# A change to a kernel

A Trainium2 kernel in raw Bass. Each change is traced through the code before it is run; then its result is given, and at the end why.

## The inputs

From the reference program:

~~~python
kernel_name = 'mk_flamingo_gated_d1_seqx_r2_4f3292'
~~~

The reference program's inputs, by name, type and shape:

~~~text
x: float32 [4, 1024, 1024]
ctx_2048: float32 [4, 1024, 1024]
g_xattn: float32 [1]
g_ffn: float32 [1]
L0_xattn_w: float32 [1024]
L0_xattn_u: float32 [1024]
L0_ffn_W0: float32 [4096, 1024]
L0_ffn_bias0: float32 [4096]
L0_ffn_W1: float32 [1024, 4096]
L0_ffn_bias1: float32 [1024]
~~~

## The kernel

This version passes the check below. Parts that the changes do not touch are left out, as marked.

~~~python
from contextlib import ExitStack
import numpy as np
import concourse.bass as bass
from concourse import mybir
ALU = mybir.AluOpType
ACT = mybir.ActivationFunctionType
F32 = mybir.dt.float32
F16 = mybir.dt.float16
P = 128
B, L, H, N = 4, 1024, 1024, 4096
CB = H // P
TILES = L // P
HALF = 512
HT = HALF // P
UNITS = 2 * CB
NB = N // P
Q = 4
STEPS = NB // Q
GROUPS1 = 2 * NB
GROUPS = GROUPS1 + 2 * CB
SLOTS = 4 * NB
BANKS = 3
RING1, RING2 = 5, 3
EPS = 1e-5
W_SCALE = 1024.0
U_MAX = 88.0
SEED = 1e-30
QUARTER = HALF // 2
FIRST = 3 * CB
LAST = FIRST + (B - 1) * UNITS
def chunk(n):
    ch, c = divmod(n, CB)
    if ch < 2:
        return 0, 0, QUARTER * ch, QUARTER, c
    return (ch - 1) // 2, (ch - 1) % 2, 0, HALF, c
LAG = 25
EARLY = ([(0, nb) for nb in range(LAG)] + [(1, nb) for nb in range(12)] +
         [x for j in range(NB - LAG) for x in ((0, LAG + j), (1, 12 + 2 * j), (1, 13 + 2 * j))] +
         [(1, nb) for nb in range(12 + 2 * (NB - LAG), NB)])
AT = {x: i for i, x in enumerate(EARLY)}
EXTRA = len(EARLY) - NB
UNIT_SLOT = {}
ADD_SLOT = {}
LN1_SLOT = {}
MEAN_SLOT = {}
VAR_AFTER, DEV_AFTER, SCALE_AFTER = 6, 8, 11
KEY_SLOT = {}
SECOND, THIRD = LAG, len(EARLY)
# ... lines 49 to 64 left out
        at, n, T = EXTRA + SLOTS * b, FIRST + UNITS * b, TILES * (b + 1)
# ... lines 66 to 77 left out
def at_slots(slot_of):
    return {k: [n for n in slot_of if slot_of[n] == k] for k in set(slot_of.values())}
UNITS_AT, KEYS_AT, ADDS_AT = at_slots(UNIT_SLOT), at_slots(KEY_SLOT), at_slots(ADD_SLOT)
LN1_AT = {k: T for T, k in LN1_SLOT.items()}
MEAN_AT = {k: half for half, k in MEAN_SLOT.items()}
VAR_AT = {k + VAR_AFTER: half for half, k in MEAN_SLOT.items()}
DEV_AT = {k + DEV_AFTER: half for half, k in MEAN_SLOT.items()}
CENTRE_AT = {k + 1 + i: (half, i) for half, k in MEAN_SLOT.items() for i in range(CB // 2)}
SCALE_AT = {k + SCALE_AFTER + i: (half, i) for half, k in MEAN_SLOT.items() for i in range(CB // 2)}
WITH_UNIT = ((0, 1), (2,), (3, 4), (5,), (6, 7), (8,), (9, 10), (11,))
BEHIND = (12, 13, 14)
PREP_SLOT = {15 + j: 1 + 2 * j for j in range(LAG - 15)}
PREP_SLOT.update({LAG + j: 34 + 3 * j for j in range(NB - LAG)})
PREP_AT = {k: g for g, k in PREP_SLOT.items()}
STORE_ORDER = (0, 1, 2, 3, 6, 8, 9, 7, 10, 11, 12, 13, 14, 4, 5, 24, 16, 17, 18, 19, 20, 21, 22, 23, 15, 25, 26,
               27, 28, 29, 30, 31)
STORE_POS = {g: i for i, g in enumerate(STORE_ORDER)}
STORE_POS.update({g: g for g in range(NB, 2 * NB)})
STORE_AT = {3 + 19 * i // 10: g for i, g in enumerate(STORE_ORDER)}
def group_of(b, k):
    if k < GROUPS1:
        return EXTRA + GROUPS * b + k
    return EXTRA + GROUPS * b + GROUPS1 + (k - GROUPS1) // Q if k % Q == Q - 1 else None
def ring_slot(g):
    if g < NB:
        return g % RING1, g // RING1
    slot = (g - NB) % RING2
    return slot, (g - NB) // RING2 + len(range(slot, NB, RING1))
def build(nc, x, xT, vT, consts, wrow, w0, w1, out):
    x2_dram = nc.dram_tensor("x2_dram", (B, CB, P, 2, HALF), F32).ap()
    x2_view = x2_dram.rearrange("b (h c) p u t -> b c u p h t", h=2)
    norms_dram = nc.dram_tensor("norms_dram", (2 * B, HT, P, 2), F32).ap()
    var_dram = nc.dram_tensor("var_dram", (2 * B, 2, HALF), F32).ap()
    parts_dram = nc.dram_tensor("parts_dram", (2 * STEPS, P, 2 * Q * 1024), F16).ap()
    with ExitStack() as ctx:
        def sb(name, shape, dt=F32):
            return ctx.enter_context(nc.sbuf_tensor(name, shape, dt))
        def ps(name, shape, dt=F32):
            return ctx.enter_context(nc.psum_tensor(name, shape, dt))
        def sem(name):
            return ctx.enter_context(nc.semaphore(name))
        def sems(name, n=2):
            return [sem(f"{name}{i}") for i in range(n)]
        share = sb("share", [P, P])
        ident, ident16 = sb("ident", [P, P]), sb("ident16", [P, P], F16)
        small = sb("small", [P, 2 + 3 * CB + NB + B * CB])
        gates, w_, u_ = small[:, 0:2], small[:, 2:2 + CB], small[:, 2 + CB:2 + 2 * CB]
        b0, b1 = small[:, 2 + 2 * CB:2 + 2 * CB + NB], small[:, 2 + 2 * CB + NB:2 + 3 * CB + NB]
        v0 = small[:, 2 + 3 * CB + NB:].rearrange("p (b c) -> p b c", b=B)
        tg = sb("tg", [P, 2])
        power, negt = sb("power", [P, 1]), sb("negt", [P, TILES])
        wn, decay = sb("wn", [P, CB]), sb("decay", [P, CB])
        wp, uu, bonus, shift = sb("wp", [P, CB]), sb("uu", [P, CB]), sb("bonus", [P, CB]), sb("shift", [P, 2, CB])
        grow = sb("grow", [P, H])
        xin = sb("xin", [P, HT, H])
        norms = [xin[:, 2 + i, :].rearrange("p (t k) -> p t k", k=2) for i in range(2)]
        ramp = grow[:, 0:HALF]
        stats, mv, rstd = sb("stats", [P, 2, 2, 6]), sb("mv", [P, 2, 2, 2]), sb("rstd", [P, 2, 2, 2])
        offset = sb("offset", [P, HT])
        xh = sb("xh", [P, H], F16)
        total = sb("total", [P, 2, HALF])
        squares = xh[:, :].bitcast(F32)
        xhs = [xh[:, :], total[:, 0, :].bitcast(F16)]
        tokens = sb("tokens", [P, 2, HT])
        V = sb("V", [P, 2, HALF])
        V4 = V[:, :, :].rearrange("p k (i t) -> p (k i) t", i=2)
        S = sb("S", [P, 2, 2, HALF + 1])
        seeds, state = sb("seeds", [P, B, CB, 2]), sb("state", [P, CB, 2])
        X2 = sb("X2", [P, UNITS, HALF])
        XT = sb("XT", [P, CB, L], F16)
        DT = sb("DT", [P, NB, L], F16)
        stage = sb("stage", [P, RING2, 1024])
        W = sb("W", [P, 2, 2, Q, 1024], F16)
        e16 = sb("e16", [P, 2, HALF], F16)
        xo = sb("xo", [P, 2, L])
        X2h = X2[:, :, :].bitcast(F16)
        ring = [stage[:, i, :] for i in range(RING2)] + [xo[:, i, :] for i in range(2)]
        accs = ps("accs", [P, BANKS, HALF])
        acc = [accs[:, i, :] for i in range(BANKS)]
        front = [ps(f"front{i}", [P, 2, HALF]) for i in range(2)]
        back = ps("back", [P, CB, P], F16)
        s_const, s_wrow = sem("s_const"), sem("s_wrow")
        s_pool0, s_dve0, s_act0 = (sem(f"s_{n}") for n in ("pool0", "dve0", "act0"))
        x_landed, v4_landed, v_landed = sems("x_landed", HT), sems("v4_landed", 4), sems("v_landed")
        xT_landed = sems("xT_landed", 8)
        x2_stored, xo_landed, out_stored = sems("x2_stored"), sems("xo_landed"), sems("out_stored")
        wst_landed, w_landed, w_stored = sems("wst_landed", RING1), sems("w_landed"), sems("w_stored", 8)
        bn_done, mv_done, ve_done, rstd_done = (sems(n) for n in ("bn_done", "mv_done", "ve_done", "rstd_done"))
        offset_done, xn_done, xn_ready, xh_ready = (
            sem(n) for n in ("offset_done", "xn_done", "xn_ready", "xh_ready"))
        norms_stored, norms_landed, ramp_ready = sems("norms_stored"), sems("norms_landed"), sem("ramp_ready")
        kc_done, ks_done, k_ready = sem("kc_done"), sem("ks_done"), sem("k_ready")
        kt_done, e_ready, y_done, x2_done = (sem(n) for n in ("kt_done", "e_ready", "y_done", "x2_done"))
        seeded, ev_done, q_done, p_done, den_done, num_done, rec_done, saved = (
            sem(n) for n in ("seeded", "ev_done", "q_done", "p_done", "den_done", "num_done", "rec_done", "saved"))
        x2t_done, xt_done, xt_copied = sem("x2t_done"), sem("xt_done"), sem("xt_copied")
        sum_done, mean_done, centred, squared, added, var_done, dev_ready, dev_done, scaled = (
            sem(n) for n in ("sum_done", "mean_done", "centred", "squared", "added", "var_done", "dev_ready",
                             "dev_done", "scaled"))
        var_stored, var_landed, dev_stored, dev_landed = (
            sem(n) for n in ("var_stored", "var_landed", "dev_stored", "dev_landed"))
        hi_done, ws_done, lo_done = sem("hi_done"), sem("ws_done"), sem("lo_done")
        mm_done, acc_drained, out_added = sem("mm_done"), sem("acc_drained"), sem("out_added")
        block = ctx.enter_context(nc.Block())
        def unit_banks(n):
            if n >= 2 * CB:
                pair = front[n % 2]
                return pair[:, 0, :], pair[:, 1, :]
            bank = front[n % 4 // 2 if n >= CB else 0][:, n % 2, :]
            return bank[:, 0:QUARTER], bank[:, QUARTER:]
        def token_banks(T):
            if T == 0:
                return accs[:, 0:2, :]
            return front[(1, 0, 1)[T - 1] if T < HT else T % 2][:, :, :]
        def piece(g, part):
            if g >= NB:
                return W[:, (g // Q) % 2, part, g % Q:g % Q + 1, :]
            i = g if g < LAG else 8 + g - LAG
            if i < 4:
                return X2h[:, CB + 2 * i + part:CB + 2 * i + part + 1, :]
            if i < 6:
                at = 4 * (i - 4) + 2 * part
                return XT[:, at:at + 2, HALF:]
            if 8 <= i < 16:
                return W[:, (i - 8) // Q, part, i % Q:i % Q + 1, :]
            if 16 <= i < 24:
                at = 4 * (i - 16) + 2 * part
                return DT[:, at:at + 2, HALF:]
            at = 8 * {6: 1, 7: 2, 24: 3}[i] + 4 * part
            return DT[:, at:at + 4, QUARTER:HALF]
        def piece_block(g, part, c):
            ap = piece(g, part)
            per = CB // ap.shape[1]
            return ap[:, c // per, P * (c % per):P * (c % per + 1)]
        def stored(engine, g):
            engine.wait_ge(w_stored[STORE_POS[g] % 8], 32 * (STORE_POS[g] // 8 + 1))
        def parts_to_w(engine, s):
            engine.dma_start(W[:, s % 2, :, :, :].rearrange("p a q n -> p (a q n)"), parts_dram[s])\
                .then_inc(w_landed[s % 2], 16)
        @block.sync
        def _(sp):
            def load_x(T):
                half, slot = T // HT, T % HT if T < TILES else T % 2
                if HT <= T < TILES + 2:
                    sp.wait_ge(kt_done, CB * (1 if T < HT + 2 else 2 if T < TILES else 3))
                if T >= TILES + 2:
                    sp.wait_ge(bn_done[0], 2 * (T - 1))
                sp.dma_start(xin[:, slot, :], x[T]).then_inc(x_landed[slot], 16)
            def store_norms(T):
                sp.wait_ge(rstd_done[0], T + 1)
                sp.dma_start(norms_dram[T // HT, T % HT], mv[:, 0, T % 2, :]).then_inc(norms_stored[T % 2], 16)
            def load_norms(half):
                for i in range(2):
                    sp.wait_ge(norms_stored[i], 16 * (half - 1) * HT // 2)
                if half >= 4:
                    sp.wait_ge(k_ready, CB * (half - 3))
                else:
                    sp.wait_ge(kt_done, FIRST)
                row = norms_dram[half:half + 1].rearrange("o a p k -> o (a p k)")
                sp.dma_start(xin[:, 2 + half % 2, :], row.to_broadcast([P, 2 * HALF])).then_inc(norms_landed[half % 2], 16)
            def load_v(n):
                b, h, off, w, c = chunk(n)
                if n < 2 * CB:
                    if n >= 4:
                        sp.wait_ge(ev_done, n - 3)
                    sp.dma_start(V4[:, n % 4, :], vT[b, c][:, off:off + w]).then_inc(v4_landed[n % 4], 16)
                else:
                    sp.wait_ge(ev_done, max(n - 1, 2 * CB))
                    sp.dma_start(V[:, n % 2, :], vT[b, CB * h + c]).then_inc(v_landed[n % 2], 16)
            def load_xT(n):
                b, h, off, w, c = chunk(n)
                if n >= 8:
                    sp.wait_ge(x2_done, n - 7)
                if n // CB == 2:
                    sp.wait_ge(mm_done, AT[1, c // 2] + 1)
# ... lines 253 to 261 left out
            def store_x2(n):
                b, h, _, _, c = chunk(n)
                i = CB * h + c
                sp.wait_ge(x2_done, n + 1)
                sp.dma_start(x2_dram[b, i // 2], X2[:, i - 1:i + 1, :]).then_inc(x2_stored[b % 2], 16)
            def load_piece(g):
                slot, n = ring_slot(g)
                if n:
                    sp.wait_ge(lo_done, NB if g < NB + RING2 and g >= NB else g - (RING1 if g < NB else RING2) + 1)
                src = w0[g] if g < NB else w1[g - NB]
                sp.dma_start(ring[slot], src).then_inc(wst_landed[slot], 16)
            def store_piece(g):
                pos = STORE_POS[g]
                sp.wait_ge(lo_done, g + 1)
                if pos >= 8:
                    sp.wait_ge(w_stored[pos % 8], 32 * (pos // 8))
                to = parts_dram[g // Q].rearrange("p (a q n) -> p a q n", a=2, q=Q)[:, :, g % Q, :]
                hi, lo = piece(g, 0), piece(g, 1)
                for part, ap in enumerate((hi, lo)):
                    sp.dma_start(to[:, part, :].rearrange("p (k n) -> p k n", k=ap.shape[1]), ap)\
                        .then_inc(w_stored[pos % 8], 16)
            def load_parts(s, groups):
                sp.wait_ge(mm_done, groups)
                parts_to_w(sp, s)
            def load_xo(b, s):
                if b or s >= 2:
                    sp.wait_ge(out_stored[s % 2], 16 * (HT * b + s // 2))
                sp.wait_ge(x2_stored[b % 2], 16 * CB * (b // 2 + 1))
                if b == 0 and s < 2:
                    sp.wait_ge(lo_done, NB)
                sp.dma_start(xo[:, s % 2, :].rearrange("p (h t) -> p h t", h=2), x2_view[b, s // 2, s % 2])\
                    .then_inc(xo_landed[s % 2], 16)
            def store_out(b, s):
                sp.wait_ge(out_added, 2 * CB * b + 2 * (s + 1))
                sp.dma_start(out[b, s], xo[:, s % 2, :]).then_inc(out_stored[s % 2], 16)
# ... lines 297 to 319 left out
            for b in range(B):
                for k in range(0 if b else -EXTRA, SLOTS):
                    K = EXTRA + SLOTS * b + k
# ... lines 323 to 366 left out
                    if K - 1 in LN1_AT and LN1_AT[K - 1] >= TILES:
                        T = LN1_AT[K - 1]
# ... lines 369 to 373 left out
                    if K - 1 in VAR_AT:
                        half = VAR_AT[K - 1]
                        sp.wait_ge(dev_ready, half - 1)
                        sp.dma_start(var_dram[half, 0:1], total[0:1, half % 2, :]).then_inc(var_stored, 16)
                        sp.wait_ge(var_stored, 16 * (half - 1))
                        sp.dma_start(tokens[:, 0, :], var_dram[half, 0].rearrange("(p k) -> p k", p=P))\
# ... lines 380 to 416 left out
        def _(pool):
            nc.gpsimd.memset(ident[:, :], 0.0).then_inc(s_pool0, 1)
            nc.gpsimd.memset(power[:, :], -0.5).then_inc(s_pool0, 1)
            nc.gpsimd.memset(share[:, :], 1.0 / H).then_inc(s_pool0, 1)
            nc.gpsimd.iota(negt[:, :], [[-P, TILES]], base=0, channel_multiplier=-1,
                           allow_small_or_imprecise_dtypes=True).then_inc(s_pool0, 1)
            nc.gpsimd.memset(seeds[:, :, :, :], SEED).then_inc(s_pool0, 1)
            pool.wait_ge(s_pool0, 5)
            nc.gpsimd.affine_select(out=ident[:, :], in_=ident[:, :], compare_op=ALU.not_equal, fill=1.0,
                                    base=0, pattern=[[-1, P]], channel_multiplier=1).then_inc(s_pool0, 1)
            pool.wait_ge(s_pool0, 6)
            nc.gpsimd.tensor_copy(ident16[:, :], ident[:, :]).then_inc(s_pool0, 1)
            pool.wait_ge(s_const, 16)
            nc.gpsimd.tensor_tensor(seeds[:, :, :, 0], seeds[:, :, :, 1], v0, ALU.mult).then_inc(s_pool0, 1)
            pool.wait_ge(s_pool0, 8)
            def seed(n):
                b, h, off, _, c = chunk(n)
                if h or off:
                    pool.wait_ge(saved, CB * (b + n // CB - 1 if b == 0 else b + 1) + c + 1)
                nc.gpsimd.tensor_copy(S[:, n % 2, :, 0], state[:, c, :] if h or off else seeds[:, b, c, :])\
                    .then_inc(seeded, 1)
            def rstd_of(i, T):
                pool.wait_ge(ve_done[i], T + 1)
                to = mv[:, 0, T % 2, 1:2] if i == 0 and T >= TILES else rstd[:, i, T % 2, 1:2]
                nc.gpsimd.tensor_tensor(to, rstd[:, i, T % 2, 0:1], power[:, :], ALU.pow)\
                    .then_inc(rstd_done[i], 1)
            def residual(n):
                pool.wait_ge(y_done, n + 1)
                pool.wait_ge(xT_landed[n % 8], 16 * (n // 8 + 1))
                b, h, off, w, c = chunk(n)
                slot = X2[:, CB * h + c, off:off + w]
                nc.gpsimd.tensor_tensor(slot, slot, S[:, n % 2, 1, 0:w], ALU.add).then_inc(x2_done, 1)
                half = 2 * b + h
                if n >= FIRST and c:
                    pool.wait_ge(x2_done, n + 1)
                    if c == 1 and half >= 4:
                        pool.wait_ge(scaled, CB * (half - 3))
                    if c > 1:
                        pool.wait_ge(sum_done, (CB - 1) * (half - 2) + c - 1)
                    nc.gpsimd.tensor_tensor(total[:, half % 2, :], X2[:, CB * h + c - 1, :] if c == 1 else
                                            total[:, half % 2, :], slot, ALU.add).then_inc(sum_done, 1)
                if h == 0:
                    if n >= CB:
                        pool.wait_ge(seeded, n + 1 if b == 0 else n - CB + 1)
                    nc.gpsimd.tensor_copy(state[:, c, :], S[:, n % 2, :, w]).then_inc(saved, 1)
                if n + 2 < LAST:
                    pool.wait_ge(x2_done, n + 1)
                    seed(n + 2)
            def lo_piece(g):
                pool.wait_ge(ws_done, g + 1)
                hi, lo = piece(g, 0), piece(g, 1)
                staged = ring[ring_slot(g)[0]].rearrange("p (k n) -> p k n", k=hi.shape[1])
                nc.gpsimd.tensor_tensor(lo, staged, hi, ALU.subtract).then_inc(lo_done, 1)
            def deviation(half):
                pool.wait_ge(var_landed, 16 * (half - 1))
                if half > 2:
                    pool.wait_ge(dev_stored, 16 * (half - 2))
                nc.gpsimd.tensor_tensor(tokens[:, 1, :], tokens[:, 0, :], power[:, :].to_broadcast([P, HT]), ALU.pow)\
                    .then_inc(dev_done, 1)
# ... lines 476 to 490 left out
            for b in range(B):
                for k in range(0 if b else -EXTRA, SLOTS):
                    K = EXTRA + SLOTS * b + k
# ... lines 494 to 504 left out
                    if K == LN1_SLOT[TILES]:
                        pool.wait_ge(xn_ready, TILES)
                        nc.gpsimd.iota(ramp, [[-1, HALF]], base=0, channel_multiplier=0,
                                       allow_small_or_imprecise_dtypes=True).then_inc(ramp_ready, 1)
                    for n in ADDS_AT.get(K, ()):
                        residual(n)
                    if K in DEV_AT:
                        deviation(DEV_AT[K])
                    if K in PREP_AT:
                        lo_piece(PREP_AT[K])
                    if b == 0 and GROUPS1 - Q <= k < GROUPS1:
                        lo_piece(NB + k - GROUPS1 + Q)
                    if b == 0 and GROUPS1 <= k < SLOTS - 2 * Q and k % (2 * Q) < Q:
                        lo_piece(NB + Q * ((k - GROUPS1) // (2 * Q) + 1) + k % Q)
        @block.scalar
        def _(act):
            act.dma_start(small[:, :], consts).then_inc(s_const, 16)
            act.wait_ge(s_const, 16)
            act.wait_ge(s_dve0, 2)
            nc.scalar.activation(tg[:, :], gates, ACT.Tanh).then_inc(s_act0, 1)
            nc.scalar.activation(decay[:, :], wn[:, :], ACT.Exp).then_inc(s_act0, 1)
            act.wait_ge(s_dve0, 4)
            nc.scalar.activation(bonus[:, :], uu[:, :], ACT.Exp).then_inc(s_act0, 1)
            def norm_x(T):
                act.wait_ge(offset_done, T + 1)
                row = xin[:, T, :]
                nc.scalar.activation(row, row, ACT.Identity, bias=offset[:, T:T + 1],
                                     scale=rstd[:, 0, T % 2, 1:2]).then_inc(xn_done, 1)
            def exps(n):
                b, h, _, _, c = chunk(n)
                if b == 0:
                    act.wait_ge(kt_done, n + 1)
                else:
                    act.wait_ge(k_ready, n - FIRST + 1)
                if n == 0:
                    act.wait_ge(s_dve0, 6)
                lack = 1 if b and h else 0
                bank = unit_banks(n)[0]
                nc.scalar.activation(bank, bank, ACT.Exp, bias=shift[:, lack, c:c + 1]).then_inc(e_ready, 1)
            def copy_xt(T):
                act.wait_ge(xt_done, T + 1)
                tile = T
                if T == HT:
                    stored(act, 4)
                    stored(act, 5)
                nc.scalar.activation(XT[:, :, P * tile:P * (tile + 1)], back[:, :, :], ACT.Copy)\
                    .then_inc(xt_copied, 1)
            def square(half, c):
                act.wait_ge(centred, CB * (half - 2) + c + 1)
                if half > 2 or c >= 2:
                    act.wait_ge(added, CB * (half - 2) + c - 1)
                nc.scalar.activation(front[1][:, c % 2, :], X2[:, CB * (half % 2) + c, :], ACT.Square)\
                    .then_inc(squared, 1)
            def load_parts(s, groups):
                act.wait_ge(mm_done, groups)
                parts_to_w(act, s)
            def hi_piece(g):
                s = g // Q
                slot, n = ring_slot(g)
                act.wait_ge(wst_landed[slot], 16 * (n + 1))
                if LAG <= g < NB:
                    act.wait_ge(mm_done, AT[1, g - LAG + 8] + 1)
                    stored(act, g - LAG + 8)
                elif s >= STEPS:
                    v = s - STEPS
                    act.wait_ge(mm_done, EXTRA + (GROUPS1 - Q * (2 - v) + Q if v < 2 else GROUPS1 + 2 * (v - 1)))
                    if v >= 2:
                        stored(act, g - 2 * Q)
                hi = piece(g, 0)
                staged = ring[slot].rearrange("p (k n) -> p k n", k=hi.shape[1])
                nc.scalar.activation(hi, staged, ACT.Copy, scale=W_SCALE).then_inc(hi_done, 1)
                act.wait_ge(hi_done, g + 1)
                nc.scalar.activation(ring[slot], ring[slot], ACT.Copy, scale=W_SCALE).then_inc(ws_done, 1)
            def gelu_early(m):
                quarter, nb = EARLY[m]
                act.wait_ge(mm_done, m + 1)
                if quarter and nb in (8, 16, 24):
                    stored(act, {8: 6, 16: 7, 24: 24}[nb])
                nc.scalar.activation(DT[:, nb, QUARTER * quarter:QUARTER * (quarter + 1)],
                                     acc[m % BANKS][:, 0:QUARTER], ACT.Gelu,
                                     bias=b0[:, nb:nb + 1], scale=1.0 / W_SCALE).then_inc(acc_drained, 1)
            def gelu(b, k):
                m = EXTRA + GROUPS * b + k
                half, nb = divmod(k, NB) if b == 0 else (k % 2, k // 2)
                act.wait_ge(mm_done, m + 1)
                nc.scalar.activation(DT[:, nb, HALF * half:HALF * (half + 1)], acc[m % BANKS], ACT.Gelu,
                                     bias=b0[:, nb:nb + 1], scale=1.0 / W_SCALE).then_inc(acc_drained, 1)
            def round_e(b, g):
                m = EXTRA + GROUPS * b + GROUPS1 + g
                act.wait_ge(mm_done, m + 1)
                if b or g >= 2:
                    act.wait_ge(out_added, 2 * CB * b + g - 1)
                nc.scalar.activation(e16[:, g % 2, :], acc[m % BANKS], ACT.Identity,
                                     bias=b1[:, g // 2:g // 2 + 1], scale=1.0 / W_SCALE).then_inc(acc_drained, 1)
            for T in range(2):
                norm_x(T)
# ... lines 601 to 611 left out
            for b in range(B):
                for k in range(0 if b else -EXTRA, SLOTS):
                    K = EXTRA + SLOTS * b + k
                    if (b, k) in ((0, NB), (1, 0)):
                        for slot in range(8):
                            act.wait_ge(w_stored[slot], 32 * (NB // 8) * (b + 1))
                    if b == 0 and NB <= k < 2 * NB - Q and k % Q == 0:
                        load_parts((k - NB) // Q + 1, EXTRA + k)
# ... lines 620 to 647 left out
        def _(dve):
# ... lines 649 to 663 left out
            def stats_x(T):
                slot = T % HT if T < TILES else T % 2
                dve.wait_ge(x_landed[slot], 16 * (T // HT + 1) if T < TILES else 16 * ((T - TILES) // 2 + 3))
                stats_of(0, T, [xin[:, slot, 0:HALF], xin[:, slot, HALF:H]], xn_done)
            def offset_x(T):
                dve.wait_ge(rstd_done[0], T + 1)
                nc.vector.tensor_scalar(offset[:, T:T + 1], mv[:, 0, T % 2, 0:1], rstd[:, 0, T % 2, 1:2], -1.0,
                                        ALU.mult, ALU.mult).then_inc(offset_done, 1)
            def norm_x(T):
                dve.wait_ge(rstd_done[0], T + 1)
                row = xin[:, T % HT, :]
                nc.vector.tensor_scalar(row, row, mv[:, 0, T % 2, 0:1], rstd[:, 0, T % 2, 1:2],
                                        ALU.subtract, ALU.mult).then_inc(xn_done, 1)
            def lessen_x(T):
                row = xin[:, T % HT, :]
                dve.wait_ge(xn_done, T + 1)
                if T == 0:
                    dve.wait_ge(s_pool0, 7)
                    dve.wait_ge(s_wrow, 16)
                    nc.vector.tensor_scalar(grow[:, :], grow[:, :], 0.0, None, ALU.max).then_inc(s_dve0, 1)
                    dve.wait_ge(s_dve0, 7)
                nc.vector.scalar_tensor_tensor(row, grow[:, :], negt[:, T % TILES:T % TILES + 1], row,
                                               ALU.mult, ALU.add).then_inc(xn_ready, 1)
            def stats_x2(T):
                dve.wait_ge(x2t_done, T + 1)
                rows = token_banks(T)
                stats_of(1, T, [rows[:, 0, :], rows[:, 1, :]], xh_ready)
            def norm_x2(T):
                dve.wait_ge(rstd_done[1], T + 1)
                if T >= 2:
                    dve.wait_ge(xt_done, T - 1)
                nc.vector.tensor_scalar(xhs[T % 2], token_banks(T).rearrange("p h c -> p (h c)"),
                                        mv[:, 1, T % 2, 0:1], rstd[:, 1, T % 2, 1:2],
                                        ALU.subtract, ALU.mult).then_inc(xh_ready, 1)
            def keys(n):
                b, h, _, _, c = chunk(n)
                half, i = 2 * b + h, CB * h + c
                E = unit_banks(n)[0]
                m, r = norms[half % 2][:, :, 0], norms[half % 2][:, :, 1]
                if i == 0:
                    if b == 1:
                        dve.wait_ge(xh_ready, TILES)
                    else:
                        dve.wait_ge(dev_ready, 2 * (b - 1))
                    dve.wait_ge(ramp_ready, 1)
                else:
                    dve.wait_ge(y_done, n - 1)
                dve.wait_ge(xT_landed[n % 8], 16 * (n // 8 + 1))
                dve.wait_ge(norms_landed[half % 2], 16 * (half // 2))
                at = n - FIRST + 1
                nc.vector.tensor_tensor(E, X2[:, i, :], m, ALU.subtract).then_inc(kc_done, 1)
                dve.wait_ge(kc_done, at)
                nc.vector.tensor_tensor(E, E, r, ALU.mult).then_inc(ks_done, 1)
                dve.wait_ge(ks_done, at)
                nc.vector.scalar_tensor_tensor(E, ramp, wp[:, c:c + 1], E, ALU.mult, ALU.add).then_inc(k_ready, 1)
            def unit(n):
                j, w, c = n % 2, chunk(n)[3], n % CB
                E, EV = unit_banks(n)
                S_p, S_q = S[:, j, 0, :], S[:, j, 1, :]
                if n < 2 * CB:
                    values = V4[:, n % 4, :]
                    dve.wait_ge(v4_landed[n % 4], 16 * (n // 4 + 1))
                else:
                    values = V[:, j, :]
                    dve.wait_ge(v_landed[j], 16 * ((n - 2 * CB) // 2 + 1))
                dve.wait_ge(e_ready, n + 1)
                nc.vector.tensor_tensor(EV, E, values, ALU.mult).then_inc(ev_done, 1)
                dve.wait_ge(seeded, n + 1)
                nc.vector.tensor_tensor_scan(S_q[:, 1:w + 1], decay[:, c:c + 1].to_broadcast([P, w]), E,
                                             S_q[:, 0:1], ALU.mult, ALU.add).then_inc(q_done, 1)
                dve.wait_ge(ev_done, n + 1)
                nc.vector.tensor_tensor_scan(S_p[:, 1:w + 1], decay[:, c:c + 1].to_broadcast([P, w]), EV,
                                             S_p[:, 0:1], ALU.mult, ALU.add).then_inc(p_done, 1)
                dve.wait_ge(q_done, n + 1)
                nc.vector.scalar_tensor_tensor(E, E, bonus[:, c:c + 1], S_q[:, 0:w], ALU.mult, ALU.add)\
                    .then_inc(den_done, 1)
                dve.wait_ge(p_done, n + 1)
                nc.vector.scalar_tensor_tensor(EV, EV, bonus[:, c:c + 1], S_p[:, 0:w], ALU.mult, ALU.add)\
                    .then_inc(num_done, 1)
                dve.wait_ge(den_done, n + 1)
                nc.vector.reciprocal(S_q[:, 0:w], E).then_inc(rec_done, 1)
                dve.wait_ge(num_done, n + 1)
                dve.wait_ge(rec_done, n + 1)
                nc.vector.scalar_tensor_tensor(S_q[:, 0:w], EV, tg[:, 0:1], S_q[:, 0:w],
                                               ALU.mult, ALU.mult).then_inc(y_done, 1)
            def centre(half, c):
                b = half // 2
                slot = X2[:, CB * (half % 2) + c, :]
                if c == 0:
                    dve.wait_ge(mean_done, half - 1)
                    dve.wait_ge(x2_stored[b % 2], 16 * CB * (b // 2 + 1))
                nc.vector.tensor_tensor(slot, slot, front[0][:, 0, :], ALU.subtract).then_inc(centred, 1)
            def add_square(half, c):
                dve.wait_ge(squared, CB * (half - 2) + c + 1)
                if c == 0:
                    if half > 2:
                        dve.wait_ge(var_done, half - 2)
                    nc.vector.tensor_copy(squares, front[1][:, 0, :]).then_inc(added, 1)
                else:
                    dve.wait_ge(added, CB * (half - 2) + c)
                    nc.vector.tensor_tensor(squares, squares, front[1][:, c % 2, :], ALU.add).then_inc(added, 1)
            def variance(half):
                dve.wait_ge(var_done, half - 1)
                nc.vector.tensor_scalar(total[:, half % 2, :], front[0][:, 1, :], EPS, None, ALU.add)\
                    .then_inc(dev_ready, 1)
            def scale(half, c):
                b, h = divmod(half, 2)
                if c == 0:
                    dve.wait_ge(dev_landed, 16 * (half - 1))
                    dve.wait_ge(mm_done, EXTRA + GROUPS * (b - 1) + GROUPS1)
                nc.vector.tensor_tensor(XT[:, c, HALF * h:HALF * (h + 1)], X2[:, CB * h + c, :],
                                        total[:, h, :], ALU.mult).then_inc(scaled, 1)
            def add_out(b, g):
                s, half = divmod(g, 2)
                dve.wait_ge(acc_drained, EXTRA + GROUPS * b + GROUPS1 + g + 1)
                dve.wait_ge(xo_landed[s % 2], 16 * (HT * b + s // 2 + 1))
                o = xo[:, s % 2, HALF * half:HALF * (half + 1)]
                nc.vector.scalar_tensor_tensor(o, e16[:, half, :], tg[:, 1:2], o, ALU.mult, ALU.add)\
                    .then_inc(out_added, 1)
            dve.wait_ge(s_pool0, 7)
            stats_x(0)
            dve.wait_ge(s_const, 16)
            nc.vector.tensor_scalar(wp[:, :], w_, 0.0, None, ALU.max).then_inc(s_dve0, 1)
            nc.vector.tensor_scalar(wn[:, :], w_, 0.0, None, ALU.min).then_inc(s_dve0, 1)
            dve.wait_ge(s_dve0, 2)
            nc.vector.tensor_tensor(uu[:, :], u_, wp[:, :], ALU.add).then_inc(s_dve0, 1)
            dve.wait_ge(s_dve0, 3)
            nc.vector.tensor_scalar(uu[:, :], uu[:, :], U_MAX, None, ALU.min).then_inc(s_dve0, 1)
            dve.wait_ge(s_dve0, 4)
            nc.vector.tensor_scalar(shift[:, 0, :], uu[:, :], 0.0, -0.5, ALU.max, ALU.mult).then_inc(s_dve0, 1)
            dve.wait_ge(s_dve0, 5)
            nc.vector.scalar_tensor_tensor(shift[:, 1, :], wp[:, :], float(-HALF), shift[:, 0, :],
                                           ALU.mult, ALU.add).then_inc(s_dve0, 1)
            offset_x(0)
            stats_x(1)
            lessen_x(0)
            offset_x(1)
            lessen_x(1)
            dve.wait_ge(s_act0, 3)
            for n in range(CB):
                unit(n)
            stats_x(2)
            stats_x2(0)
            offset_x(2)
            stats_x2(1)
            norm_x2(0)
            stats_x(3)
            norm_x2(1)
            lessen_x(2)
            offset_x(3)
            lessen_x(3)
            for b in range(B):
                for k in range(0 if b else -EXTRA, SLOTS):
                    K = EXTRA + SLOTS * b + k
                    if K == SECOND:
                        stats_x(4)
# ... lines 820 to 851 left out
                    if K in SCALE_AT:
                        half, i = SCALE_AT[K]
                        scale(half, 2 * i)
                        scale(half, 2 * i + 1)
                    if k > GROUPS1 and k % Q == 1 and k >= GROUPS1 + Q:
                        add_out(b, (k - GROUPS1) // Q - 1)
                    if b and k == 1:
                        add_out(b - 1, 2 * CB - 1)
            add_out(B - 1, 2 * CB - 1)
        @block.tensor
        def _(pe):
            def transpose_piece(n, T):
                c, j = n % CB, T % 2 if n < 2 * CB else T % HT
                bank = unit_banks(n)[0]
                return nc.tensor.transpose(bank[:, P * j:P * (j + 1)], xin[:, T % HT, P * c:P * (c + 1)], ident[:, :])
            def unit(n):
                ch, c = divmod(n, CB)
                tiles = ((0, 1), (2, 3), range(HT, TILES))[ch]
                if c == 0:
                    pe.wait_ge(xn_ready, tiles[-1] + 1)
                if ch == 1 and c in (2, 3):
                    pe.wait_ge(xh_ready, 2)
                elif ch == 1 and c >= 4:
                    pe.wait_ge(y_done, n - 3)
                elif ch == 2 and c < 2:
                    pe.wait_ge(xh_ready, 3 + c)
                else:
                    pe.wait_ge(y_done, n - 1)
                for T in tiles:
                    mm = transpose_piece(n, T)
                mm.then_inc(kt_done, 1)
            def token_piece(T, c):
                return nc.tensor.transpose(token_banks(T)[:, c // HT, P * (c % HT):P * (c % HT + 1)],
                                           X2[:, CB * (T // HT) + c, P * (T % HT):P * (T % HT + 1)], ident[:, :])
            def tokens_x2(T):
                ready = (2 if T < HT else 3) * CB
                pe.wait_ge(x2_done, ready)
                pe.wait_ge(y_done, ready)
                pe.wait_ge(xh_ready, T - 1)
                for c in range(CB):
                    mm = token_piece(T, c)
                mm.then_inc(x2t_done, 1)
            def channels_x2(T):
                pe.wait_ge(xh_ready, T + 1)
                if T:
                    pe.wait_ge(xt_copied, T)
                for c in range(CB):
                    mm = nc.tensor.transpose(back[:, c, :], xhs[T % 2][:, P * c:P * (c + 1)], ident16[:, :])
                mm.then_inc(xt_done, 1)
            def means(half):
                pe.wait_ge(sum_done, (CB - 1) * (half - 1))
                pe.wait_ge(y_done, FIRST + UNITS * (half // 2))
                if half % 2:
                    pe.wait_ge(dev_ready, half - 2)
                nc.tensor.matmul(front[0][:, 0, :], share[:, :], total[:, half % 2, :], start=True, stop=True)\
                    .then_inc(mean_done, 1)
            def variances(half):
                pe.wait_ge(added, CB * (half - 1))
                nc.tensor.matmul(front[0][:, 1, :], share[:, :], squares, start=True, stop=True)\
                    .then_inc(var_done, 1)
            def group_early(m):
                quarter, nb = EARLY[m]
                pe.wait_ge(lo_done, nb + 1)
                if m >= BANKS:
                    pe.wait_ge(acc_drained, m - BANKS + 1)
                for c in range(CB):
                    for part in range(2):
                        mm = nc.tensor.matmul(acc[m % BANKS][:, 0:QUARTER], piece_block(nb, part, c),
                                              XT[:, c, QUARTER * quarter:QUARTER * (quarter + 1)],
                                              start=(c == 0 and part == 0), stop=(c == CB - 1 and part == 1))
                mm.then_inc(mm_done, 1)
            def group1(b, k):
                m = EXTRA + GROUPS * b + k
                if b == 0:
                    half, nb = divmod(k, NB)
                    if nb % Q == 0:
                        pe.wait_ge(w_landed[(nb // Q) % 2], 16 * (nb // Q // 2 + 1))
                else:
                    nb, half = divmod(k, 2)
                    if k % (2 * Q) == 0:
                        pe.wait_ge(w_landed[(nb // Q) % 2], 16 * (Q + CB * (b - 1) + nb // Q // 2 + 1))
                if m >= BANKS:
                    pe.wait_ge(acc_drained, m - BANKS + 1)
                for c in range(CB):
                    for part in range(2):
# ... lines 937 to 940 left out
            def quarter2(b, k):
# ... lines 942 to 944 left out
                if b == 0 and half == 0:
                    pe.wait_ge(lo_done, NB + Q * s + q + 1)
                if b and half == 0 and q == 0:
                    pe.wait_ge(w_landed[s % 2], 16 * (Q + CB * (b - 1) + Q + s // 2 + 1))
                if q == 0:
                    pe.wait_ge(acc_drained, m - BANKS + 1)
                if g == 0 and q == Q - 1:
                    pe.wait_ge(acc_drained, EXTRA + GROUPS * b + GROUPS1)
                for c in range(CB):
                    nb = CB * q + c
                    for part in range(2):
                        mm = nc.tensor.matmul(acc[m % BANKS], W[:, s % 2, part, q, P * c:P * (c + 1)],
                                              DT[:, nb, HALF * half:HALF * (half + 1)],
                                              start=(nb == 0 and part == 0), stop=(nb == NB - 1 and part == 1))
                if q == Q - 1:
                    mm.then_inc(mm_done, 1)
            pe.wait_ge(s_pool0, 7)
            for T in range(2):
                pe.wait_ge(xn_ready, T + 1)
                for n in range(2):
                    mm = transpose_piece(n, T)
                    if T == 1:
                        mm.then_inc(kt_done, 1)
            for n in range(2, CB + 2):
                if n < CB:
                    unit(n)
                c = n - 2
                pe.wait_ge(x2_done, c + 1)
                for T in range(2):
                    mm = token_piece(T, c)
                    if c == CB - 1:
                        mm.then_inc(x2t_done, 1)
            for T in range(2):
                channels_x2(T)
            for b in range(B):
                for k in range(0 if b else -EXTRA, SLOTS):
                    K = EXTRA + SLOTS * b + k
                    for n in UNITS_AT.get(K, ()):
                        if n < FIRST:
                            unit(n)
                    if K == SECOND:
                        tokens_x2(2)
# ... lines 987 to 999 left out
                    if k == 0 and b:
                        pe.wait_ge(scaled, UNITS * b)
                    if K in (0, SECOND, THIRD):
                        pe.wait_ge(xt_copied, {0: 2, SECOND: HT, THIRD: TILES}[K])
                    if K < len(EARLY):
                        group_early(K)
# ... lines 1006 to 1009 left out
def kernel(x, ctx_2048, g_xattn, g_ffn, L0_xattn_w, L0_xattn_u, L0_ffn_W0, L0_ffn_bias0, L0_ffn_W1,
# ... lines 1011 to 1013 left out
    def blocks(v, n):
        return np.asarray(v).reshape(n, P).T
    def units(v):
        return np.asarray(v).reshape(B, 2, HALF, CB, P).transpose(0, 1, 3, 4, 2).reshape(B, UNITS, P, HALF)
# ... lines 1018 to 1032 left out
    args = {n: nc.dram_tensor(f"{n}_in", a.shape, mybir.dt.from_np(a.dtype), kind="ExternalInput").ap()
            for n, a in arrays.items()}
    out = nc.dram_tensor("out", (B, CB, P, L), F32, kind="ExternalOutput").ap()
# ... lines 1036 to 1039 left out
~~~

## The check

Each version is built for the chip and then run in the instruction-level simulator with its race detector on. The run must end, and the outputs must be finite and agree with the reference within bounds. A version can fail by a data race, a semaphore race, a deadlock, NaN or inf, wrong values, a read of memory that it has not written, or a refusal by the build. The simulator fills memory that was never written with NaN and refuses most reads of bytes that still belong to an earlier tile.

## Change 1, to the kernel above

~~~diff
--- before.py
+++ after.py
@@ -139,6 +139,8 @@
         squares = xh[:, :].bitcast(F32)
         xhs = [xh[:, :], total[:, 0, :].bitcast(F16)]
         tokens = sb("tokens", [P, 2, HT])
+        EA = total[:, 0, :].rearrange("p (j t) -> p j t", j=2)
+        EVA = total[:, 1, :].rearrange("p (j t) -> p j t", j=2)
         V = sb("V", [P, 2, HALF])
         V4 = V[:, :, :].rearrange("p k (i t) -> p (k i) t", i=2)
         S = sb("S", [P, 2, 2, HALF + 1])
@@ -150,6 +152,8 @@
         W = sb("W", [P, 2, 2, Q, 1024], F16)
         e16 = sb("e16", [P, 2, HALF], F16)
         xo = sb("xo", [P, 2, L])
+        lower, upper = e16[:, :, :].rearrange("p h t -> p (h t)").bitcast(F32), squares
+        diag = [(lower if c < 4 else upper)[:, P * (c % 4):P * (c % 4 + 1)] for c in range(CB)]
         X2h = X2[:, :, :].bitcast(F16)
         ring = [stage[:, i, :] for i in range(RING2)] + [xo[:, i, :] for i in range(2)]
         accs = ps("accs", [P, BANKS, HALF])
@@ -158,6 +162,7 @@
         back = ps("back", [P, CB, P], F16)
         s_const, s_wrow = sem("s_const"), sem("s_wrow")
         s_pool0, s_dve0, s_act0 = (sem(f"s_{n}") for n in ("pool0", "dve0", "act0"))
+        diag_done, dmm_done, nmm_done = sem("diag_done"), sem("dmm_done"), sem("nmm_done")
         x_landed, v4_landed, v_landed = sems("x_landed", HT), sems("v4_landed", 4), sems("v_landed")
         xT_landed = sems("xT_landed", 8)
         x2_stored, xo_landed, out_stored = sems("x2_stored"), sems("xo_landed"), sems("out_stored")
@@ -183,7 +188,12 @@
             if n >= 2 * CB:
                 pair = front[n % 2]
                 return pair[:, 0, :], pair[:, 1, :]
-            bank = front[n % 4 // 2 if n >= CB else 0][:, n % 2, :]
+            if n < CB:
+                return (back[:, :, :].rearrange("p c t -> p (c t)").bitcast(F32) if n % 2 else acc[2])[:, 0:QUARTER], None
+            bank = front[n % 4 // 2][:, n % 2, :]
+            return bank[:, 0:QUARTER], bank[:, QUARTER:]
+        def first_banks(n):
+            bank = front[0][:, n % 2, :]
             return bank[:, 0:QUARTER], bank[:, QUARTER:]
         def token_banks(T):
             if T == 0:
@@ -525,6 +535,10 @@
             nc.scalar.activation(decay[:, :], wn[:, :], ACT.Exp).then_inc(s_act0, 1)
             act.wait_ge(s_dve0, 4)
             nc.scalar.activation(bonus[:, :], uu[:, :], ACT.Exp).then_inc(s_act0, 1)
+            act.wait_ge(s_act0, 3)
+            act.wait_ge(s_pool0, 7)
+            for c in range(CB):
+                nc.scalar.activation(diag[c], ident[:, :], ACT.Copy, scale=bonus[:, c:c + 1]).then_inc(diag_done, 1)
             def norm_x(T):
                 act.wait_ge(offset_done, T + 1)
                 row = xin[:, T, :]
@@ -540,7 +554,11 @@
                     act.wait_ge(s_dve0, 6)
                 lack = 1 if b and h else 0
                 bank = unit_banks(n)[0]
-                nc.scalar.activation(bank, bank, ACT.Exp, bias=shift[:, lack, c:c + 1]).then_inc(e_ready, 1)
+                if 2 <= n < CB:
+                    act.wait_ge(ev_done, n - 1)
+                    act.wait_ge(dmm_done, n - 1)
+                nc.scalar.activation(EA[:, n % 2, :] if n < CB else bank, bank, ACT.Exp, bias=shift[:, lack, c:c + 1])\
+                    .then_inc(e_ready, 1)
             def copy_xt(T):
                 act.wait_ge(xt_done, T + 1)
                 tile = T
@@ -716,6 +734,29 @@
                 nc.vector.tensor_tensor(E, E, r, ALU.mult).then_inc(ks_done, 1)
                 dve.wait_ge(ks_done, at)
                 nc.vector.scalar_tensor_tensor(E, ramp, wp[:, c:c + 1], E, ALU.mult, ALU.add).then_inc(k_ready, 1)
+            def scans_first(n):
+                j, w, c = n % 2, QUARTER, n
+                E, EV = EA[:, j, :], EVA[:, j, :]
+                S_p, S_q = S[:, j, 0, :], S[:, j, 1, :]
+                dve.wait_ge(seeded, n + 1)
+                dve.wait_ge(e_ready, n + 1)
+                nc.vector.tensor_tensor_scan(S_q[:, 1:w + 1], decay[:, c:c + 1].to_broadcast([P, w]), E,
+                                             S_q[:, 0:1], ALU.mult, ALU.add).then_inc(q_done, 1)
+                dve.wait_ge(v4_landed[n % 4], 16 * (n // 4 + 1))
+                if n >= 2:
+                    dve.wait_ge(nmm_done, n - 1)
+                nc.vector.tensor_tensor(EV, E, V4[:, n % 4, :], ALU.mult).then_inc(ev_done, 1)
+                dve.wait_ge(ev_done, n + 1)
+                nc.vector.tensor_tensor_scan(S_p[:, 1:w + 1], decay[:, c:c + 1].to_broadcast([P, w]), EV,
+                                             S_p[:, 0:1], ALU.mult, ALU.add).then_inc(p_done, 1)
+            def quotient_first(n):
+                j, w = n % 2, QUARTER
+                den, num = first_banks(n)
+                S_q = S[:, j, 1, 0:w]
+                dve.wait_ge(nmm_done, n + 1)
+                nc.vector.reciprocal(S_q, den).then_inc(rec_done, 1)
+                dve.wait_ge(rec_done, n + 1)
+                nc.vector.scalar_tensor_tensor(S_q, num, tg[:, 0:1], S_q, ALU.mult, ALU.mult).then_inc(y_done, 1)
             def unit(n):
                 j, w, c = n % 2, chunk(n)[3], n % CB
                 E, EV = unit_banks(n)
@@ -740,9 +781,9 @@
                 dve.wait_ge(p_done, n + 1)
                 nc.vector.scalar_tensor_tensor(EV, EV, bonus[:, c:c + 1], S_p[:, 0:w], ALU.mult, ALU.add)\
                     .then_inc(num_done, 1)
-                dve.wait_ge(den_done, n + 1)
+                dve.wait_ge(den_done, n - CB + 1)
                 nc.vector.reciprocal(S_q[:, 0:w], E).then_inc(rec_done, 1)
-                dve.wait_ge(num_done, n + 1)
+                dve.wait_ge(num_done, n - CB + 1)
                 dve.wait_ge(rec_done, n + 1)
                 nc.vector.scalar_tensor_tensor(S_q[:, 0:w], EV, tg[:, 0:1], S_q[:, 0:w],
                                                ALU.mult, ALU.mult).then_inc(y_done, 1)
@@ -800,8 +841,11 @@
             offset_x(1)
             lessen_x(1)
             dve.wait_ge(s_act0, 3)
+            scans_first(0)
             for n in range(CB):
-                unit(n)
+                if n + 1 < CB:
+                    scans_first(n + 1)
+                quotient_first(n)
             stats_x(2)
             stats_x2(0)
             offset_x(2)
@@ -869,7 +913,9 @@
                 tiles = ((0, 1), (2, 3), range(HT, TILES))[ch]
                 if c == 0:
                     pe.wait_ge(xn_ready, tiles[-1] + 1)
-                if ch == 1 and c in (2, 3):
+                if ch == 0:
+                    pe.wait_ge(e_ready, n - 1)
+                elif ch == 1 and c in (2, 3):
                     pe.wait_ge(xh_ready, 2)
                 elif ch == 1 and c >= 4:
                     pe.wait_ge(y_done, n - 3)
@@ -880,6 +926,20 @@
                 for T in tiles:
                     mm = transpose_piece(n, T)
                 mm.then_inc(kt_done, 1)
+            def terms(n):
+                j, w = n % 2, QUARTER
+                den, num = first_banks(n)
+                pe.wait_ge(diag_done, n + 1)
+                if n >= 2:
+                    pe.wait_ge(y_done, n - 1)
+                pe.wait_ge(e_ready, n + 1)
+                nc.tensor.matmul(den, diag[n], EA[:, j, :], start=True, stop=False)
+                pe.wait_ge(q_done, n + 1)
+                nc.tensor.matmul(den, ident[:, :], S[:, j, 1, 0:w], start=False, stop=True).then_inc(dmm_done, 1)
+                pe.wait_ge(ev_done, n + 1)
+                nc.tensor.matmul(num, diag[n], EVA[:, j, :], start=True, stop=False)
+                pe.wait_ge(p_done, n + 1)
+                nc.tensor.matmul(num, ident[:, :], S[:, j, 0, 0:w], start=False, stop=True).then_inc(nmm_done, 1)
             def token_piece(T, c):
                 return nc.tensor.transpose(token_banks(T)[:, c // HT, P * (c % HT):P * (c % HT + 1)],
                                            X2[:, CB * (T // HT) + c, P * (T % HT):P * (T % HT + 1)], ident[:, :])
@@ -965,10 +1025,15 @@
                     mm = transpose_piece(n, T)
                     if T == 1:
                         mm.then_inc(kt_done, 1)
-            for n in range(2, CB + 2):
-                if n < CB:
-                    unit(n)
-                c = n - 2
+            for c in range(CB):
+                terms(c)
+                if c + 2 < CB:
+                    unit(c + 2)
+                if c >= 2:
+                    pe.wait_ge(x2_done, c - 1)
+                    for T in range(2):
+                        token_piece(T, c - 2)
+            for c in range(CB - 2, CB):
                 pe.wait_ge(x2_done, c + 1)
                 for T in range(2):
                     mm = token_piece(T, c)
~~~

### Trace

1. The diff in order.
- EA and EVA: views of `total[:, 0, :]` and `total[:, 1, :]`, two slots of 256 fp32 each.
- `lower` (e16 as fp32), `upper` (`squares`, that is xh), and `diag`: eight [128,128] fp32 views.
- Three new semaphores: diag_done, dmm_done, nmm_done.
- `unit_banks(n)` for n < 8 becomes `back` as fp32 (odd) or acc[2] (even), with no EV. `first_banks` is front[0] bank n%2.
- ScalarE: eight diag builds after bonus.
- `exps`: for n < 8 writes EA, with two added waits from n = 2.
- VectorE: `scans_first`, `quotient_first`.
- `unit`: den_done and num_done thresholds fall by 8.
- VectorE opening: software-pipelined calls.
- PE `unit`: chunk 0 waits e_ready n-1.
- PE `terms`: four matmuls.
- PE opening loop reordered.

2. Shapes. xh is 1024 fp16, so `squares` is 512 fp32, and c%4 slices of 128 fill it. e16 flattened is 1024 fp16, also 512 fp32. EA slots are 2 x 256 = 512. `back` is 8 x 128 fp16 = 2048 bytes, one bank, 512 fp32; slice 0:256 fits. No new SBUF or PSUM tensor is made. The transposes take fp32 `xin` to an fp32 view, so dtypes agree.

3. Diag build. `act.wait_ge(s_act0, 3)` covers Tanh, Exp, Exp, so bonus is written. `act.wait_ge(s_pool0, 7)` covers the affine_select that makes `ident` (increment 6). Does the Pool side need ScalarE first? For that count it needs nothing: its wait for s_const, whose DMA ScalarE issues earlier, comes after the seventh increment. `scale=bonus[:, c:c+1]` is a [P,1] pointer; the Trainium skill allows scale to be one for an ACTIVATE. Output is SBUF. No cycle.

4. Overlap of diag with other users. xh is next written by `norm_x2(0)`, on VectorE after `quotient_first(7)`, whose `dve.wait_ge(nmm_done, 8)` follows every PE read of diag[4..7]. e16 is next written by `round_e`, which waits for mm_done of a group that PE issues long after `terms(7)`. Both reuses are ordered.

5. Overlap of EA. `norm_x2(1)` writes `xhs[1]`, which is total[:, 0]. It too follows nmm_done 8. `residual` writes total only for n >= FIRST = 24. Closed.

6. exps for n = 2 rewrites EA slot 0. Readers of n = 0: the q scan, the EV multiply, the first den matmul. `ev_done >= 1` covers the multiply. `dmm_done >= 1` comes from the second den matmul, which PE issued after waiting q_done 1, and the skill's TensorE page says matmuls start and complete in program order. All three readers are covered. For n = 7: ev_done 6 and dmm_done 6 cover n = 5, the same slot.

7. PSUM source banks. PE unit(2) waits `e_ready >= 1`, so exps(0) has read acc[2]; unit(3) waits 2, so `back` is free; unit(7) waits 6, covering n = 5. Opening transposes for n = 0, 1 go to two different, unused banks. Later: group_early m = 2 writes acc[2] with no acc_drained wait. Is exps(6) done? PE itself waited e_ready 7 in terms(6), before that group. `channels_x2` writes `back` after PE waited e_ready 8 in terms(7). Safe.

8. Bank choice against token pieces. T = 0 writes accs banks 0 and 1; T = 1 writes front[1]. terms uses front[0] only and exps uses acc[2] or back. No bank is shared across engines at once.

9. Accumulation in front[0][n%2]. den is columns 0:256, num 256:512, one bank. `den start=True`, `den start=False`, then `num start=True`, `num start=False`. The num start clears the bank's bits but not data, and den is already complete, so its values stay. `diag.T @ EA` gives bonus·E per partition, and `ident.T @ S` adds the shifted state: columns 0:w, as in the old formula. Zeros times finite E add nothing. The values match, up to fp32 rounding.

10. Reuse of front[0]. terms(2) waits y_done 1, so quotient_first(0) has read both halves; terms(7) waits 6, covering n = 5. The readers wait nmm_done n+1, so VectorE never reads while PE writes that bank. Afterwards PE unit(8) waits y_done 7 (n = 6 finished, same bank), and unit(9) waits 8. Units 10 and 11 use front[1], under xh_ready as before.

11. S. seed(2) overwrites column 0 of slot 0 after x2_done 1, behind y_done 1, behind nmm_done 1: PE reads of S for n = 0 are over. scans_first(2) waits seeded 3. quotient_first writes S_q 0:256 only after nmm; the state copy uses column 256, untouched. EVA slot: scans_first(2) waits nmm_done 1, after p_done 1. Closed.

12. Deadlock trace. VectorE: scans 0, scans 1, quotient 0, scans 2, quotient 1, and so on. PE: terms 0 (needs scans 0), unit 2, terms 1 (needs scans 1), unit 3, terms 2.
- scans 2 needs seeded 3 (quotient 0, earlier on VectorE), e_ready 3 (unit 2, ev_done 1, dmm_done 1) and nmm_done 1. All are met.
- quotient 1 needs terms 1, issued before terms 2 on PE.
- PE after terms 2: unit 4, then x2_done 1 from quotient 0. Then terms 3 needs y_done 2 (quotient 1) and scans 3, whose seed(3) follows quotient 1. exps(3) had kt_done 4 from unit 3.
- Last: terms 7 needs scans 7, which VectorE issues before quotient 6; scans 7 needs seeded 8 from quotient 5 and nmm_done 6. Then token pieces 5, 6 and 7 follow x2_done 6, 7 and 8.
No cycle. V4 reload n = 4 waits ev_done 1, given by scans 0.

ScalarE lines 601 to 611 are left out. exps(2..7) now wait on terms and scans of units two back, which ask for no newer exps of ScalarE, so among the exps increasing order of n suffices there.

13. Counts. ev, q, p, rec and y each rise by 8 in the first chunk. den_done and num_done do not, and `unit` starts at n = 8 with `n - CB + 1` = 1. kt_done still rises once per n. x2t_done is raised by T = 0 and T = 1 at c = 7, as before. Each new semaphore has one engine as its incrementer.

14. Operands. The final product reads num in PSUM and S_q in SBUF: one PSUM tensor input. Its `tg` is covered by `dve.wait_ge(s_act0, 3)`. The reciprocal reads PSUM and writes SBUF. Matmul operands are all fp32 in SBUF, with N = 256. All are legal.

15. Weighing. No fault follows from the printed lines. The riskiest new access is the reuse of EA by exps, closed by `act.wait_ge(ev_done, n - 1)` and `act.wait_ge(dmm_done, n - 1)` together; next is the fp32 view of `back`, ordered by PE's own e_ready waits. Remaining doubt lies with builder checks on the fp16 PSUM bitcast and on the Copy with pointer scale. The forecast is a pass.

Verdict before the run: it passes the check (chance of passing: 80 in 100).

### Result

The version passed the check. It also gave the right result on a Trainium2 chip.

## Why change 1 passed

A near version failed with a data race:

~~~text
PsumBankConflict: PSUM bank conflict (core 0): DVE READ(front0) and the earlier PE WRITE(front0) both use PSUM bank 3, partitions 0-31, and nothing orders them: the earlier instruction is PE instruction #10 and engine DVE is only synchronized with PE instructions through #6.
Prior Instruction I-6065 :  PE Matmult out=[dt.float32@front0_set+128:[[1024, 128], [1, 128]]] in=[dt.float32@ident_set:[[128, 128], [1, 128]], dt.float32@xin_set+1280:[[4096, 128], [1, 128]]] start_tensor_calc=True stop_tensor_calc=True is_transpose=True tile_size=(128, 128) tile_position=(0, 0)  update:S[kt_done]++1
[cut]
~~~

From that version to this one:

~~~diff
--- before.py
+++ after.py
@@ -189,8 +189,11 @@
                 pair = front[n % 2]
                 return pair[:, 0, :], pair[:, 1, :]
-            bank = front[n % 4 // 2 if n >= CB else 0][:, n % 2, :]
+            if n < CB:
+                return (back[:, :, :].rearrange("p c t -> p (c t)").bitcast(F32) if n % 2 else acc[2])[:, 0:QUARTER], None
+            bank = front[n % 4 // 2][:, n % 2, :]
             return bank[:, 0:QUARTER], bank[:, QUARTER:]
         def first_banks(n):
-            return front[0][:, n % 2, QUARTER:], acc[2][:, QUARTER * (n % 2):QUARTER * (n % 2 + 1)]
+            bank = front[0][:, n % 2, :]
+            return bank[:, 0:QUARTER], bank[:, QUARTER:]
         def token_banks(T):
             if T == 0:
@@ -751,7 +754,6 @@
                 den, num = first_banks(n)
                 S_q = S[:, j, 1, 0:w]
-                dve.wait_ge(dmm_done, n + 1)
+                dve.wait_ge(nmm_done, n + 1)
                 nc.vector.reciprocal(S_q, den).then_inc(rec_done, 1)
-                dve.wait_ge(nmm_done, n + 1)
                 dve.wait_ge(rec_done, n + 1)
                 nc.vector.scalar_tensor_tensor(S_q, num, tg[:, 0:1], S_q, ALU.mult, ALU.mult).then_inc(y_done, 1)
~~~

The easiest break is a PSUM bank: PE runs ahead to `unit(n + 2)` while VectorE still reads the quotient of unit n. In chunk 0 PE waits only `pe.wait_ge(e_ready, n - 1)`, which shows that ScalarE has read the old keys and says nothing of VectorE's quotient of unit n - 2.

This version therefore sends those keys to `acc[2]` and `back`, and both sums to `front[0][:, n % 2, :]`. VectorE reads that bank only after `dve.wait_ge(nmm_done, n + 1)`, and PE writes it again only after `pe.wait_ge(y_done, n - 1)` in `terms`.

The near version kept the keys in the first half of the front[0] bank (columns 0:256) and den in the second. The message's PE write, at `front0_set+128` from `xin_set+1280` with `kt_done`, is the second transpose of `unit(2)`, PE #10. VectorE was synchronized through #6, the closing den matmul of `terms(0)`, so the read is `reciprocal` of unit 0, behind `dmm_done`; num lay in `acc[2]` there. Different columns do not help: the Trainium skill's PSUM page counts bank and quadrant. The `nmm_done` wait is needed too, since num now shares den's bank.

The rule is in the message and on that page. The near version's own run on a chip is not shown.

The trace in hindsight. Steps 7, 8 and 10 decided it: keys in `acc[2]` or `back`, and front[0] reused only after y_done. Recounted: `terms(2)` waits y_done 1, `terms(7)` waits 6, `unit(8)` waits 7, `unit(9)` waits 8, and `unit(3)` waits e_ready 2, all as the code gives them. Step 15 named the EA reuse as riskiest; the near run shows the front[0] bank as a place that did break, and step 10 had closed it. Step 12 rested partly on the left-out ScalarE lines, for the order of `exps`. The pass settles that, and the doubts about the fp16 bitcast of `back` and the Copy with a pointer scale.

To carry over. When a change lets TensorE run ahead of VectorE, list every PSUM bank that the early transposes write and find the wait that covers VectorE's last read of that whole bank, since disjoint columns do not separate them.
